# A change to a kernel

A Trainium2 kernel in raw Bass. Each change is traced through the code before it is run; then its result is given, and at the end why.

## The inputs

From the reference program:

~~~python
kernel_name = 'mk_gnn_preln_d4_gnn_r32_41ba97'
~~~

The reference program's inputs, by name, type and shape:

~~~text
x: float32 [3125, 128]
src: int32 [103125]
dst: int32 [103125]
edge_attr_64: float32 [103125, 64]
edge_type_100: int32 [103125]
L0_gnn_msg_w1: float32 [192, 128]
L0_gnn_msg_b1: float32 [128]
L0_gnn_msg_w2: float32 [128, 128]
L0_gnn_msg_b2: float32 [128]
L0_gnn_upd_w1: float32 [256, 128]
L0_gnn_upd_b1: float32 [128]
L0_gnn_upd_w2: float32 [128, 128]
L0_gnn_upd_b2: float32 [128]
L1_gnn_W: float32 [128, 128]
L1_gnn_attn: float32 [256]
L1_gnn_rel_emb: float32 [100, 1]
L2_gnn_W: float32 [128, 128]
L2_gnn_b: float32 [128]
L3_gnn_W_self: float32 [128, 128]
L3_gnn_b_self: float32 [128]
L3_gnn_W_neigh: float32 [128, 128]
L3_gnn_b_neigh: float32 [128]
~~~

## The kernel

This version passes the check below. Parts that the changes do not touch are left out, as marked.

~~~python
from contextlib import ExitStack
import concourse.bass as bass
# ... lines 3 to 8 stand in the diff
AX = mybir.AxisListType
ds = bass.ds
P = 128
D = 128
N = 3125
NT = -(-N // P)
NP = NT * P
NR = N - (NT - 1) * P
ED = 64
E = 103125
EC = -(-E // P)
ER = E - (P - 1) * EC
NREL = 100
BINS = NT * NT
ROW = 68
CH = 13
# ... lines 25 to 38 stand in the diff
    def __call__(self, ins):
        ins.then_inc(self.sem, 1)
        self.count += 1
        self.eng.wait_ge(self.sem, self.count if self.i is None else self.i * self.per + self.count)
# ... lines 43 to 48 left out
        self.count = self.base + total * self.per
        return done
def build(nc, x, src, dst, ea, et, w1, b1, w2, b2, u1, c1, u2, c2,
          W1, attn, rel, W2, bb2, Ws, bs, Wn, bn, out):
    sortd = nc.dram_tensor("sorted_rows", [TT * P, ROW], F32, kind=INTERNAL).ap()
    ar = nc.dram_tensor("count_matrices", [(NT + 1) * P * NT, 2 * P], F32, kind=INTERNAL).ap()
# ... lines 55 to 57 left out
    with ExitStack() as top:
        def tsb(name, shape, dt=F32):
            return top.enter_context(nc.sbuf_tensor(name, shape, dt))
        def sem(name):
            return top.enter_context(nc.semaphore(name))
        X = tsb("X", [P, NT, D])
        H = tsb("H", [P, NT, D])
        HT = tsb("HT", [P, NP])
        ident = tsb("ident", [P, P])
        iota128 = tsb("iota128", [P, P])
        stats = tsb("stats", [P, NT, 6])
        mv = tsb("mv", [P, NT, 2])
        rstd = tsb("rstd", [P, NT])
        nbias = tsb("nbias", [P, NT])
        eps = tsb("eps", [P, 1])
        ones = tsb("ones", [P, P])
        DEG = tsb("DEG", [P, NT])
        wl = {}
        for name in ("w1a", "w2", "u1a", "u1b", "u2", "W1", "W2", "WsT", "WnT"):
            wl[name] = tsb("sb_" + name, [P, P])
        w1b = tsb("sb_w1b", [ED, D])
        brow = {}
# ... lines 80 to 83 left out
        def msb(name, shape, dt=F32):
            return mid.enter_context(nc.sbuf_tensor(name, shape, dt))
        table = msb("table", [P, 4, TCOL])
# ... lines 87 to 136 stand in the diff
                def _(dve):
                    for c, (a, b) in enumerate(CUTS[0::2]):
                        nc.vector.tensor_copy(AGT[:, a:b], num[:, 2 * c, 0:b - a])
                @block.scalar
                def _(act):
                    for c, (a, b) in enumerate(CUTS[1::2]):
                        nc.scalar.activation(AGT[:, a:b], num[:, 2 * c + 1, 0:b - a], ACT.Copy)
        with ExitStack() as ctx:
            wraw = [ctx.enter_context(nc.sbuf_tensor("wraw%d" % k, [P, P], F32)) for k in range(2)]
            tp = ctx.enter_context(nc.psum_tensor("ld_tp", [P, 2, BANK], F32))
            s_ld = sem("loads")
            s_ms = sem("memsets")
            s_x = sem("x_padding")
            s_id = sem("identity")
            s_t = sem("w_transposed")
# ... lines 152 to 166 left out
            def _(pool):
                nc.gpsimd.iota(iota128[:], pattern=[[1, P]], base=0, channel_multiplier=0,
                               allow_small_or_imprecise_dtypes=True)
                nc.gpsimd.memset(ident[:], 0.0).then_inc(s_ms, 1)
                pool.wait_ge(s_ms, 1)
                nc.gpsimd.affine_select(out=ident[:], in_=ident[:], compare_op=ALU.not_equal, fill=1.0, base=0,
                                        pattern=[[-1, P]], channel_multiplier=1).then_inc(s_id, 1)
            @block.vector
            def _(dve):
                nc.vector.memset(X[:], 0.0).then_inc(s_x, 1)
# ... lines 177 to 179 left out
                for k, name in enumerate(("WsT", "WnT")):
                    dve.wait_ge(s_t, k + 1)
                    nc.vector.tensor_copy(wl[name][:], tp[:, k, 0:P])
            @block.tensor
            def _(pe):
                pe.wait_ge(s_id, 1)
# ... lines 186 to 192 stand in the diff
            raw = sb("raw", [P, 3, EC], I32)
            hi = sb("hi", [P, 2, EC], I32)
            lo = sb("lo", [P, 3, EC])
            tile = sb("tile", [P, 2, EC])
# ... lines 197 to 205 left out
            with ExitStack() as ctx:
                SUB = 62
                ohd = ctx.enter_context(nc.sbuf_tensor("ohd", [P, 2, SUB, NT], F16))
                ohs = ctx.enter_context(nc.sbuf_tensor("ohs", [P, 2, SUB, NT], F16))
# ... lines 210 to 212 left out
                cnt = ctx.enter_context(nc.sbuf_tensor("cnt", [NT, 8, NT], F32))
                cnti = ctx.enter_context(nc.sbuf_tensor("cnti", [NT, 2, NT], I32))
# ... lines 215 to 251 left out
                def _(act):
                    act.wait_ge(s_z, 2)
                    z = G * 2
                    sv = sortd.rearrange("(n p k) w -> n p (k w)", p=P, k=z)
                    with act.Fori(0, TT // z) as n:
                        act.dma_start(sv[ds(n, 1)].squeeze(0), zrow[:].rearrange("p k w -> p (k w)")).then_inc(s_zd, 16)
                    act.wait_ge(s_zd, 16 * (TT // z))
# ... lines 259 to 283 left out
                def _(dve):
# ... lines 285 to 296 left out
                    for n in range(EC // SUB):
# ... lines 298 to 304 left out
                        ins.then_inc(s_oh, 1)
                    dve.wait_ge(s_mm, EC // SUB)
                    link(nc.vector.tensor_copy(cnt[:, 0:2, :], hist[:, :, 0:NT]))
                    link(nc.vector.tensor_tensor(cnt[:, 2, :], cnt[:, 0, :], cnt[:, 1, :], ALU.add))
                    link(nc.vector.tensor_scalar(cnt[:, 2, :], cnt[:, 2, :], float(P - 1), float(P), ALU.add, ALU.max))
                    link(nc.vector.tensor_copy(cnti[:, 0, :], cnt[:, 2, :]))
# ... lines 311 to 322 stand in the diff
                        for j in range(TCOL):
                            link(nc.vector.tensor_scalar(junk[:], incb[:], kidx[:, k, j:j + 1], None, ALU.is_le,
                                                         ALU.add, accum_out=table[:, k, j:j + 1]))
                    link(nc.vector.tensor_tensor(table[:, 0, :], table[:, 0, :], table[:, 1, :], ALU.is_equal))
# ... lines 327 to 341 left out
                def _(pe):
                    for n in range(EC // SUB):
                        pe.wait_ge(s_oh, n + 1)
                        for c in range(SUB):
                            a = n * SUB + c
                            last = nc.tensor.matmul(hist[:, a % 2, 0:NT], ohs[:, n % 2, c, :], ohd[:, n % 2, c, :],
# ... lines 348 to 361 left out
                def _(pe):
                    for k in range(4):
                        last = nc.tensor.transpose(tp[:, k, :], table[:, k, :], ident[:])
                    last.then_inc(s_t, 1)
                @block.vector
                def _(dve):
                    dve.wait_ge(s_t, 1)
                    nc.vector.tensor_copy(tT[:], tp[:]).then_inc(s_c, 1)
                    dve.wait_ge(s_b, 80)
                    nc.vector.tensor_copy(tilei[:], tf[:])
# ... lines 372 to 380 left out
            with ExitStack() as ctx:
                rows = ctx.enter_context(nc.sbuf_tensor("rows", [P, 2, CH, ROW], F32))
# ... lines 383 to 406 left out
                    def load(i, h, first):
                        if not first:
                            sp.wait_ge(s_sc[h], i * (16 * CH))
                        c0 = (i * 2 + h) * CH
                        sp.dma_start(rows[0:P - 1, h, :, 0:ED],
                                     ea[0:(P - 1) * EC, :].rearrange("(p c) d -> p c d", c=EC)[:, ds(c0, CH), :]).then_inc(s_row[h], 16)
# ... lines 413 to 514 left out
                def _(pool):
                    def step(i):
                        for h in range(2):
# ... lines 518 to 520 left out
                            for c in range(CH):
                                pool.wait_ge(s_int, i * (2 * CH) + h * CH + c + 1)
                                pool.sem_inc(s_go, 1)
                                pool.indirect_dma_start(
                                    sortd, bass.IndirectOffsetOnAxis(ap=posi[:, h, c:c + 1], axis=0),
                                    rows[:, h, c, :], None).then_inc(s_sc[h], 16)
                    step(0)
                    with pool.Fori(1, NCH // 2) as i:
                        step(i)
                    for h in range(2):
                        pool.wait_ge(s_sc[h], 16 * CH * (NCH // 2))
# ... lines 532 to 711 stand in the diff
            AG = ctx.enter_context(nc.sbuf_tensor("AG", [P, NP], F32))
            Y2 = ctx.enter_context(nc.sbuf_tensor("Y2", [P, 2, BANK], F32))
            c02 = ctx.enter_context(nc.sbuf_tensor("c02", [P, 1], F32))
            tp = ctx.enter_context(nc.psum_tensor("u_tp", [P, 2, BANK], F32))
            tr = ctx.enter_context(nc.psum_tensor("u_tr", [1, 2, BANK], F32))
            mm = ctx.enter_context(nc.psum_tensor("u_mm", [P, 2, BANK], F32))
            po = ctx.enter_context(nc.psum_tensor("u_po", [P, 2, BANK], F32))
            s_t = sem("u_transposed")
            s_tc = sem("u_transposed_copied")
            s_a = sem("u_aggregate")
            s_ac = sem("u_aggregate_copied")
            s_h = sem("u_hidden")
            s_y = sem("u_hidden_02")
            s_hc = sem("u_hidden_done")
            s_o = sem("u_out")
            s_x = sem("u_x")
            s_c = sem("u_bias_02")
# ... lines 729 to 731 left out
            def _(pe):
                def turn(c):
# ... lines 734 to 748 left out
                def hidden(c):
                    a, b = CUTS[c]
                    nc.tensor.matmul(mm[:, 1, 0:b - a], wl["u1a"][:], HT[:, a:b], start=True, stop=False)
                    pe.wait_ge(s_ac, c + 1)
                    nc.tensor.matmul(mm[:, 1, 0:b - a], wl["u1b"][:], AG[:, a:b], start=False, stop=True).then_inc(s_h, 1)
# ... lines 754 to 769 left out
            def _(act):
                nc.scalar.activation(c02[:], c1col[:], ACT.Copy, scale=0.2).then_inc(s_c, 1)
                act.wait_ge(s_c, 1)
                for c, (a, b) in enumerate(CUTS):
# ... lines 774 to 776 left out
                    nc.scalar.activation(Y2[:, c % 2, 0:b - a], mm[:, 1, 0:b - a], ACT.Identity, scale=0.2,
                                         bias=c02[:, 0:1]).then_inc(s_y, 1)
            @block.vector
            def _(dve):
                def copy(c):
                    a, b = CUTS[c]
                    dve.wait_ge(s_t, c + 1)
                    nc.vector.tensor_copy(ST[:, a:b], tp[:, c % 2, 0:b - a])
                    nc.vector.tensor_copy(OD[:, a:b], tr[:, c % 2, 0:b - a]).then_inc(s_tc, 1)
                copy(0)
                for c, (a, b) in enumerate(CUTS):
                    if c + 1 < NC:
                        copy(c + 1)
                    dve.wait_ge(s_y, c + 1)
                    nc.vector.scalar_tensor_tensor(ST[:, a:b], mm[:, 1, 0:b - a], c1col[:, 0:1], Y2[:, c % 2, 0:b - a],
                                                   ALU.add, ALU.max).then_inc(s_hc, 1)
                    for t in range(a // P, b // P):
# ... lines 794 to 800 stand in the diff
            ss = lay.enter_context(nc.sbuf_tensor("ss", [P, 3, NT], F32))
            sd = lay.enter_context(nc.sbuf_tensor("sd", [P, NT], F32))
            mn = lay.enter_context(nc.sbuf_tensor("mn", [P, 2], F32))
            MX = lay.enter_context(nc.sbuf_tensor("MX", [P, NP], F32))
            DG = lay.enter_context(nc.sbuf_tensor("DG", [P, NP], F32))
            with ExitStack() as ctx:
                WT = ctx.enter_context(nc.sbuf_tensor("WT", [P, P], F32))
                at = ctx.enter_context(nc.sbuf_tensor("at", [P, 2], F32))
                wa = ctx.enter_context(nc.sbuf_tensor("wa", [P, 2], F32))
                m1 = ctx.enter_context(nc.sbuf_tensor("m1", [P, 1], F32))
                m2 = ctx.enter_context(nc.sbuf_tensor("m2", [1, 1], F32))
                tp = ctx.enter_context(nc.psum_tensor("s_tp", [P, BANK], F32))
                pw = ctx.enter_context(nc.psum_tensor("s_pw", [P, BANK], F32))
                pss = ctx.enter_context(nc.psum_tensor("s_pss", [P, BANK // 2, 2], F32))
                pt = ctx.enter_context(nc.psum_tensor("s_pt", [1, BANK], F32))
                pb = ctx.enter_context(nc.psum_tensor("s_pb", [P, BANK], F32))
# ... lines 817 to 819 left out
                s_ch = sem("a_chain")
                block = ctx.enter_context(nc.Block())
                @block.sync
                def _(sp):
                    with nc.allow_non_contiguous_dma(reason="the attention vector as two columns"):
                        sp.dma_start(at[:], attn.rearrange("(a d) -> d a", a=2)).then_inc(s_ld, 16)
                    sp.wait_ge(s_ld, 16)
# ... lines 827 to 871 left out
                    def load(s, h):
                        a, b = HALF[h]
                        sp.dma_start(ab[:, a:b, :], arv[ds(s, 1), :, a:b, 0:P].squeeze(0)).then_inc(s_ld[h], 16)
# ... lines 875 to 896 left out
                def _(pool):
                    def step(s, first):
                        for h, (a, b) in enumerate(HALF):
                            pool.wait_ge(s_ld[h], s * 16 + 16)
                            if not first:
                                pool.wait_ge(s_dg, s * 2 + h - 1)
                            nc.gpsimd.tensor_tensor(DGv[:, a:b, :], DGv[:, a:b, :], ab[:, a:b, :], ALU.add).then_inc(s_dg, 1)
                    step(0, True)
                    with pool.Fori(1, NT) as s:
                        step(s, False)
# ... lines 907 to 955 left out
                def _(sp):
                    sp.wait_ge(s_mc, 1)
                    sp.dma_start(nodes_row.rearrange("a (t p) -> (a t) p", p=P), dT[:]).then_inc(s_b, 16)
                    sp.wait_ge(s_b, 16)
                    sp.dma_start(RB[:].rearrange("p a n -> p (a n)"),
                                 nodes_row.rearrange("a n -> (a n)").partition_broadcast(P)).then_inc(s_b, 16)
                    sp.wait_ge(s_b, 32)
# ... lines 963 to 992 left out
                    def load(s, h):
                        a, b = HALF[h]
                        sp.dma_start(arb[:, a:b, :, :].rearrange("p q a d -> p (q a d)"),
                                     arv[ds(s, 1), :, a:b, :].squeeze(0).rearrange("p q c -> p (q c)")).then_inc(s_ld[h], 16)
# ... lines 997 to 1044 left out
                    def step(s, first):
                        for h, (a, b) in enumerate(HALF):
                            pool.wait_ge(s_ax, s * 2 + h + 1)
                            if not first:
                                pool.wait_ge(s_dn, s * 2 + h - 1)
                            nc.gpsimd.tensor_tensor(MXv[:, a:b, :], MXv[:, a:b, :], tmp2[:, a:b, :], ALU.add).then_inc(s_dn, 1)
# ... lines 1051 to 1073 left out
            with ExitStack() as ctx:
# ... lines 1075 to 1078 left out
                s_ch = sem("q_chain")
                s_o = sem("q_out")
                s_x = sem("q_x")
                block = ctx.enter_context(nc.Block())
                @block.tensor
                def _(pe):
                    for t in range(NT):
                        last = nc.tensor.matmul(pden[:, t:t + 1], MX[:, t * P:(t + 1) * P], ones[:, 0:1], start=True, stop=True)
                    last.then_inc(s_d, 1)
                    for t in range(NT):
                        if t >= 2:
                            pe.wait_ge(s_x, t - 1)
                        nc.tensor.matmul(po[:, t % 2, 0:D], DG[:, t * P:(t + 1) * P], wl["W1"][:], start=True, stop=True).then_inc(s_o, 1)
                @block.vector
                def _(dve):
                    link = Chain(dve, s_ch)
                    dve.wait_ge(s_d, 1)
                    link(nc.vector.tensor_scalar(rden[:], pden[:, 0:NT], 1e-30, None, ALU.max))
                    link(nc.vector.reciprocal(rden[:], rden[:]))
                    for t in range(NT):
# ... lines 1099 to 1105 stand in the diff
                ab = ctx.enter_context(nc.sbuf_tensor("ab" + tag, [P, R, NT, P], F32))
                hw = ctx.enter_context(nc.sbuf_tensor("hw" + tag, [P, R, D], F32))
                num = ctx.enter_context(nc.psum_tensor("num" + tag, [P, len(CUTS), BANK], F32))
                s_ld = [sem("g_load%d_" % r + tag) for r in range(R)]
                s_w = sem("g_stationary" + tag)
# ... lines 1111 to 1113 left out
                with nc.Block() as block:
                    @block.sync
                    def _(sp):
                        def load(s, r):
                            sp.dma_start(ab[:, r, :, :], arv[ds(s, 1), :, :, 0:P].squeeze(0)).then_inc(s_ld[r], 16)
# ... lines 1119 to 1154 left out
        with ExitStack() as lay:
# ... lines 1156 to 1164 left out
                def _(dve):
                    link = Chain(dve, s_ch)
                    link(nc.vector.tensor_scalar(dinv[:, 2, :], DEG[:], 1.0, None, ALU.add))
                    link(nc.vector.reciprocal(dinv[:, 1, :], dinv[:, 2, :]))
                    dve.wait_ge(s_a, 1)
                    nc.vector.reciprocal(dinv[:, 0, :], dinv[:, 2, :])
                @block.scalar
                def _(act):
                    act.wait_ge(s_ch, 2)
                    nc.scalar.activation(dinv[:, 2, :], dinv[:, 2, :], ACT.Sqrt).then_inc(s_a, 1)
                @block.sync
                def _(sp):
                    sp.dma_start(bbc[:], bb2.partition_broadcast(P)).then_inc(s_l, 16)
                    sp.wait_ge(s_l, 16)
            gather_product("2", dinv[:, 0, :], AGT)
            with ExitStack() as ctx:
# ... lines 1181 to 1194 left out
                def _(pe):
                    for t in range(NT):
                        if t >= 2:
                            pe.wait_ge(s_z, t - 1)
                        nc.tensor.matmul(pb[:, t % 2, 0:D], HT[:, t * P:(t + 1) * P], wl["W2"][:], start=True, stop=True)
                        nc.tensor.matmul(pa[:, t % 2, 0:D], AGT[:, t * P:(t + 1) * P], wl["W2"][:], start=True,
                                         stop=True).then_inc(s_p, 1)
                @block.scalar
                def _(act):
                    for t in range(NT):
# ... lines 1205 to 1207 left out
                        nc.scalar.activation(Y[:, t % 2, :], pb[:, t % 2, 0:D], ACT.Copy, scale=dinv[:, 1, t:t + 1]).then_inc(s_y, 1)
# ... lines 1209 to 1211 left out
                def _(dve):
                    link = Chain(dve, s_ch)
                    for t in range(NT):
                        dve.wait_ge(s_y, t + 1)
                        nc.vector.scalar_tensor_tensor(Z[:, t, :], pa[:, t % 2, 0:D], dinv[:, 0, t:t + 1], Y[:, t % 2, :],
                                                       ALU.mult, ALU.add).then_inc(s_z, 1)
# ... lines 1218 to 1221 left out
                    link(nc.vector.scalar_tensor_tensor(Q[:], Q[:], 2.0, Q[:], ALU.add, ALU.mult))
                    link(nc.vector.tensor_tensor(Z[:], Z[:], Q[:], ALU.mult))
                    link(nc.vector.tensor_scalar(Q[:], Q[:], 2.0, None, ALU.add))
# ... lines 1225 to 1231 stand in the diff
                Z = ctx.enter_context(nc.sbuf_tensor("Z3", [P, 2, D], F32))
                rdeg = ctx.enter_context(nc.sbuf_tensor("rdeg", [P, NT], F32))
                pa = ctx.enter_context(nc.psum_tensor("pa3", [P, 2, BANK], F32))
                pb = ctx.enter_context(nc.psum_tensor("pb3", [P, 2, BANK], F32))
                s_ch = sem("f_chain")
                s_r = sem("f_degree")
                s_p = sem("f_products")
                s_y = sem("f_neighbours")
                s_z = sem("f_sum")
                s_x = sem("f_x")
# ... lines 1242 to 1253 left out
                def _(act):
                    act.wait_ge(s_r, 1)
                    for t in range(NT):
                        act.wait_ge(s_p, t + 1)
                        if t >= 2:
                            act.wait_ge(s_z, t - 1)
                        nc.scalar.activation(Y[:, t % 2, :], pb[:, t % 2, 0:D], ACT.Copy, scale=rdeg[:, t:t + 1]).then_inc(s_y, 1)
# ... lines 1261 to 1298 left out
~~~

## The check

Each version is built for the chip and then run in the instruction-level simulator with its race detector on. The run must end, and the outputs must be finite and agree with the reference within bounds. A version can fail by a data race, a semaphore race, a deadlock, NaN or inf, wrong values, a read of memory that it has not written, or a refusal by the build. The simulator fills memory that was never written with NaN and refuses most reads of bytes that still belong to an earlier tile.

## Change 1, to the kernel above

~~~diff
--- before.py
+++ after.py
@@ -3,6 +3,7 @@
 from concourse import mybir
 F32 = mybir.dt.float32
 F16 = mybir.dt.float16
+BF16 = mybir.dt.bfloat16
 I32 = mybir.dt.int32
 ALU = mybir.AluOpType
 ACT = mybir.ActivationFunctionType
@@ -25,14 +26,17 @@
 NCH = EC // CH
 assert EC % (2 * CH) == 0
 G = 4
-STEPS = -(-(EC + BINS) // G)
-TT = STEPS * G
+RING = 4
+LOOPS = -(-(EC + BINS + NT * (G - 1)) // (G * RING))
+TT = LOOPS * RING * G
 TCOL = -(-TT // P)
 DUMMY = NT * P * NT
 EPS = 1e-5
 BANK = 512
 CUTS = [(a, min(a + BANK, NP)) for a in range(0, NP, BANK)]
 INTERNAL = "Internal"
+def back(i, k, n):
+    return (i + (k - n) // RING if (k - n) // RING else i), (k - n) % RING
 class Chain:
     def __init__(self, eng, sem):
         self.eng, self.sem, self.count, self.i, self.per = eng, sem, 0, None, 0
@@ -87,50 +91,47 @@
         tilei = msb("tilei", [1, 3, TT], I32)
         keep = msb("keep", [P, TT])
         S = msb("S", [P, NT + 1, D + 1])
-        def layernorm(tag, weights=None):
+        s_ln = {name: sem("ln_" + name) for name in ("stats", "root", "h", "turned", "copied", "chain")}
+        NQ = -(-NT // 4)
+        def layernorm(r):
             with ExitStack() as ctx:
-                tp = ctx.enter_context(nc.psum_tensor("ln_tp" + tag, [P, 2, BANK], F32))
-                s_st = sem("ln_stats" + tag)
-                s_var = sem("ln_var" + tag)
-                s_h = sem("ln_h" + tag)
-                s_t = sem("ln_t" + tag)
-                s_c = sem("ln_c" + tag)
-                s_ch = sem("ln_chain" + tag)
+                tp = ctx.enter_context(nc.psum_tensor("ln_tp%d" % r, [P, 2, BANK], F32))
                 block = ctx.enter_context(nc.Block())
                 @block.vector
                 def _(dve):
-                    link = Chain(dve, s_ch)
+                    link = Chain(dve, s_ln["chain"])
+                    link.count = 2 * r
                     for t in range(NT):
                         last = nc.vector.bn_stats(stats[:, t, :], X[:, t, :])
                     link(last)
                     for t in range(NT):
                         last = nc.vector.bn_aggr(mv[:, t, :], stats[:, t, :])
-                    last.then_inc(s_st, 1)
-                    dve.wait_ge(s_var, 1)
+                    last.then_inc(s_ln["stats"], 1)
+                    dve.wait_ge(s_ln["root"], r + 1)
                     link(nc.vector.reciprocal(rstd[:], rstd[:]))
                     nc.vector.scalar_tensor_tensor(nbias[:], mv[:, :, 0], -1.0, rstd[:],
-                                                   ALU.mult, ALU.mult).then_inc(s_st, 1)
-                    for g in range(0, NT, 4):
-                        k = min(4, NT - g)
-                        dve.wait_ge(s_t, g // 4 + 1)
-                        nc.vector.tensor_copy(HT[:, g * P:(g + k) * P], tp[:, g // 4 % 2, 0:k * P]).then_inc(s_c, 1)
+                                                   ALU.mult, ALU.mult).then_inc(s_ln["stats"], 1)
+                    for g in range(NQ):
+                        k = min(4, NT - 4 * g)
+                        dve.wait_ge(s_ln["turned"], r * NQ + g + 1)
+                        nc.vector.tensor_copy(HT[:, 4 * g * P:(4 * g + k) * P], tp[:, g % 2, 0:k * P]).then_inc(s_ln["copied"], 1)
                 @block.scalar
                 def _(act):
-                    act.wait_ge(s_st, 1)
-                    nc.scalar.activation(rstd[:], mv[:, :, 1], ACT.Sqrt, bias=eps[:, 0:1]).then_inc(s_var, 1)
-                    act.wait_ge(s_st, 2)
+                    act.wait_ge(s_ln["stats"], 2 * r + 1)
+                    nc.scalar.activation(rstd[:], mv[:, :, 1], ACT.Sqrt, bias=eps[:, 0:1]).then_inc(s_ln["root"], 1)
+                    act.wait_ge(s_ln["stats"], 2 * r + 2)
                     for t in range(NT):
                         nc.scalar.activation(H[:, t, :], X[:, t, :], ACT.Relu, bias=nbias[:, t:t + 1],
-                                             scale=rstd[:, t:t + 1]).then_inc(s_h, 1)
+                                             scale=rstd[:, t:t + 1]).then_inc(s_ln["h"], 1)
                 @block.tensor
                 def _(pe):
                     for t in range(NT):
-                        pe.wait_ge(s_h, t + 1)
+                        pe.wait_ge(s_ln["h"], r * NT + t + 1)
                         if t % 4 == 0 and t >= 8:
-                            pe.wait_ge(s_c, t // 4 - 1)
+                            pe.wait_ge(s_ln["copied"], r * NQ + t // 4 - 1)
                         last = nc.tensor.transpose(tp[:, t // 4 % 2, (t % 4) * P:(t % 4 + 1) * P], H[:, t, :], ident[:])
                         if t % 4 == 3 or t == NT - 1:
-                            last.then_inc(s_t, 1)
+                            last.then_inc(s_ln["turned"], 1)
         def evacuate(tag, num, AGT):
             with nc.Block() as block:
                 @block.vector
@@ -186,7 +187,7 @@
                 pe.wait_ge(s_ld, 16 * 19)
                 for k in range(2):
                     nc.tensor.transpose(tp[:, k, 0:P], wraw[k][:], ident[:]).then_inc(s_t, 1)
-        layernorm("0")
+        layernorm(0)
         with ExitStack() as srt:
             def sb(name, shape, dt=F32):
                 return srt.enter_context(nc.sbuf_tensor(name, shape, dt))
@@ -311,12 +312,16 @@
                     link(nc.vector.tensor_single_scalar(cnti[:, 1, :], cnti[:, 0, :], 7, ALU.logical_shift_right))
                     link(nc.vector.tensor_copy(cnt[:, 2, :], cnti[:, 1, :]))
                     link(nc.vector.tensor_tensor_scan(cnt[:, 3, :], ones[0:NT, 0:NT], cnt[:, 2, :], 0.0, ALU.mult, ALU.add))
-                    nc.vector.tensor_copy(cnt[:, 7, 0:1], cnt[:, 3, NT - 1:NT]).then_inc(s_rt, 1)
+                    link(nc.vector.tensor_scalar(cnt[:, 7, 2:3], cnt[:, 3, NT - 1:NT], float(G - 1), None, ALU.add))
+                    link(nc.vector.tensor_copy(cnti[:, 0, 0:1], cnt[:, 7, 2:3]))
+                    link(nc.vector.tensor_single_scalar(cnti[:, 1, 0:1], cnti[:, 0, 0:1], -G, ALU.bitwise_and))
+                    nc.vector.tensor_copy(cnt[:, 7, 0:1], cnti[:, 1, 0:1]).then_inc(s_rt, 1)
                     dve.wait_ge(s_pre, 1)
                     link(nc.vector.tensor_copy(cnt[:, 7, 1:2], pre[:, 0:1]))
                     link(nc.vector.tensor_scalar(cnt[:, 6, :], cnt[:, 3, :], cnt[:, 7, 1:2], None, ALU.add))
                     link(nc.vector.tensor_tensor(cnt[:, 3, :], cnt[:, 6, :], cnt[:, 2, :], ALU.subtract))
                     link(nc.vector.tensor_scalar(cnt[:, 4, :], cnt[:, 3, :], float(P), None, ALU.mult))
+                    link(nc.vector.tensor_tensor(cnt[:, 6, NT - 1:NT], cnt[:, 7, 0:1], cnt[:, 7, 1:2], ALU.add))
                     nc.vector.tensor_tensor(cnt[:, 5, :], cnt[:, 4, :], cnt[:, 0, :], ALU.add).then_inc(s_st, 1)
                     dve.wait_ge(s_bo, 80)
                     for k in range(3):
@@ -532,180 +537,258 @@
         with ExitStack() as ctx:
             def sb(name, shape, dt=F32):
                 return ctx.enter_context(nc.sbuf_tensor(name, shape, dt))
-            NB = 2
-            PN = sb("PN", [P, NT + 1, D])
-            rt = sb("rt", [P, NB, G, ROW])
-            mov = sb("mov", [P, 4, 3 * P + 1])
-            ohs = sb("ohs_e", [P, 4, P])
-            eT = sb("eT", [ED, 4, P])
-            dT = sb("dT", [P, 4, P])
-            y02 = sb("y02", [P, 4, P])
-            acc = sb("acc", [P, 4, 2 * P])
-            pq = ctx.enter_context(nc.psum_tensor("pq", [P, 2, 4, P], F32))
-            px = ctx.enter_context(nc.psum_tensor("px", [P, 2, BANK], F32))
-            pm = ctx.enter_context(nc.psum_tensor("pm", [P, 2, BANK], F32))
+            def pb(name, shape, dt=F32):
+                return ctx.enter_context(nc.psum_tensor(name, shape, dt))
+            PN = sb("PN", [P, NT + 1, 3, D], BF16)
+            pr = sb("pr", [P, 2, 2, D])
+            iota16 = sb("iota16", [P, P], BF16)
+            ident16 = sb("ident16", [P, P], BF16)
+            rt = sb("rt", [P, RING, G, ROW])
+            ohd = sb("ohd_e", [P, RING, G, P], BF16)
+            ohw = sb("ohw_e", [P, RING, G, P])
+            ohs = sb("ohs_e", [P, RING, G, P])
+            ohs16 = sb("ohs16_e", [P, RING, G, P], BF16)
+            dT = sb("dT", [P, 2, G, P], BF16)
+            eT = sb("eT", [ED, 2, G, P])
+            y02 = sb("y02", [P, 2, G, P])
+            hid = sb("hid", [P, 2, G, D + 1])
+            acc = sb("acc", [P, G, 2 * P])
+            pdt = pb("pdt", [P, 2 * G, P], BF16)
+            pet = pb("pet", [P, G, P])
+            px = pb("px", [P, 2, G, P])
+            pm = pb("pm", [P, 2, 2, 2 * P])
+            ps = pb("ps", [P, 2, BANK])
             s_pn = sem("e_pn")
             s_pc = sem("e_pn_copied")
-            s_rt = [sem("e_rows_a"), sem("e_rows_b")]
-            s_oh = sem("e_onehots")
-            s_tp = sem("e_transposed")
-            s_tc = sem("e_transposes_copied")
+            s_pr = sem("e_pn_parts")
+            s_k = sem("e_constants")
+            s_rt = [sem("e_rows%d" % r) for r in range(RING)]
+            s_od = sem("e_dst_onehots")
+            s_os = sem("e_src_onehots")
+            s_o16 = sem("e_src_onehots16")
+            s_td = sem("e_dst_turned")
+            s_te = sem("e_features_turned")
+            s_cd = sem("e_dst_copied")
+            s_ce = sem("e_features_copied")
             s_x = sem("e_hidden")
             s_y = sem("e_hidden_02")
             s_g = sem("e_leaky")
-            s_m = sem("e_products")
+            s_m = sem("e_pair_products")
             s_acc = sem("e_accumulated")
-            s_w = [sem("e_written%d" % k) for k in range(4)]
-            s_one = sem("e_ones")
-            s_sa = sem("e_sums")
+            s_sp = sem("e_group_sums")
+            s_sa = sem("e_sums_added")
+            s_w = [sem("e_written%d" % k) for k in range(G)]
+            s_ro = sem("e_rows_out")
             block = ctx.enter_context(nc.Block())
-            assert STEPS % NB == 0
-            LOOPS = STEPS // NB
-            K = NB * G
             sv = sortd.rearrange("(n j p) w -> n p j w", p=P, j=G)
+            GROUPS = LOOPS * RING
             @block.sync
             def _(sp):
-                def load(n, b):
-                    sp.dma_start(rt[:, b, :, :], sv[ds(n, 1)].squeeze(0)).then_inc(s_rt[b], 16)
-                def step(i, last):
-                    for k in range(K):
-                        n = i * K + k
-                        row = nc.sync.value_load(tilei[0:1, 2, ds(n, 1)], min_val=0, max_val=DUMMY + 3)
-                        sp.wait_ge(s_acc, n + 1)
-                        sp.dma_start(ar[ds(row, P, NT), :], acc[:, k % 4, :]).then_inc(s_w[k % 4], 16)
-                        if k % G == G - 1 and not last:
-                            load(i * NB + NB + k // G, k // G)
-                for b in range(NB):
-                    load(b, b)
+                def load(n, r):
+                    sp.dma_start(rt[:, r, :, :], sv[ds(n, 1)].squeeze(0)).then_inc(s_rt[r], 16)
+                def step(i, k, more):
+                    n = i * RING + k
+                    rows = [nc.sync.value_load(tilei[0:1, 2, ds(n * G + j, 1)], min_val=0, max_val=DUMMY + 3) for j in range(G)]
+                    for j in range(G):
+                        sp.wait_ge(s_acc, n * G + j + 1)
+                        sp.dma_start(ar[ds(rows[j], P, NT), :], acc[:, j, :]).then_inc(s_w[j], 16)
+                    if more:
+                        sp.wait_ge(s_ro, n + 1)
+                        load(n + RING, k)
+                for r in range(RING):
+                    load(r, r)
                 with sp.Fori(0, LOOPS - 1) as i:
-                    step(i, False)
-                step(LOOPS - 1, True)
-                for k in range(4):
-                    sp.wait_ge(s_w[k], 16 * TT // 4)
+                    for k in range(RING):
+                        step(i, k, True)
+                for k in range(RING):
+                    step(LOOPS - 1, k, False)
+                for k in range(G):
+                    sp.wait_ge(s_w[k], 16 * TT // G)
+            @block.gpsimd
+            def _(pool):
+                def step(i, k, first):
+                    n = i * RING + k
+                    pool.wait_ge(s_rt[k], i * 16 + 16)
+                    if not first:
+                        pool.wait_ge(s_m, 2 * (n - RING) + 2)
+                        pool.wait_ge(s_o16, n - RING + 1)
+                    for j in range(G):
+                        last = nc.gpsimd.tensor_scalar(ohs[:, k, j, :], iota128[:], rt[:, k, j, ED + 1:ED + 2], None, ALU.is_equal)
+                    last.then_inc(s_os, 1)
+                    pool.wait_ge(s_os, n + 1)
+                    pool.sem_inc(s_ro, 1)
+                for k in range(RING):
+                    step(0, k, True)
+                with pool.Fori(1, LOOPS) as i:
+                    for k in range(RING):
+                        step(i, k, False)
             @block.scalar
             def _(act):
-                def step(i, first):
-                    for k in range(K):
-                        n = i * K + k
-                        act.wait_ge(s_tp, n + 1)
-                        if not (first and k < 4):
-                            act.wait_ge(s_x, n - 3)
-                        nc.scalar.activation(dT[:, k % 4, :], pq[:, k % 2, 0, :], ACT.Copy)
-                        nc.scalar.activation(eT[:, k % 4, :], pq[0:ED, k % 2, 1, :], ACT.Copy).then_inc(s_tc, 1)
-                        if first and k == 0:
-                            continue
-                        half(i, k - 1)
-                def half(i, k):
-                    n = i * K + k
+                def copies(i, k, first):
+                    n = i * RING + k
+                    if not (first and k < 2):
+                        act.wait_ge(s_x, n - 1)
+                    act.wait_ge(s_td, n + 1)
+                    nc.scalar.activation(dT[:, k % 2, :, :], pdt[:, 0:G, :], ACT.Copy).then_inc(s_cd, 1)
+                    act.wait_ge(s_te, n + 1)
+                    nc.scalar.activation(eT[:, k % 2, :, :], pet[0:ED, :, :], ACT.Copy).then_inc(s_ce, 1)
+                    if not first:
+                        act.wait_ge(s_m, 2 * (n - RING) + 2)
+                    act.wait_ge(s_os, n + 1)
+                    nc.scalar.activation(ohs16[:, k, :, :], ohs[:, k, :, :], ACT.Copy).then_inc(s_o16, 1)
+                def scaled(i, k, first):
+                    n = i * RING + k
                     act.wait_ge(s_x, n + 1)
-                    nc.scalar.activation(y02[:, k % 4, :], px[:, k % 2, 0:D], ACT.Copy, scale=0.2).then_inc(s_y, 1)
-                step(0, True)
+                    if not (first and k < 2):
+                        act.wait_ge(s_g, n - 1)
+                    nc.scalar.activation(y02[:, k % 2, :, :], px[:, k % 2, :, :], ACT.Copy, scale=0.2).then_inc(s_y, 1)
+                def step(i, k, first):
+                    copies(i, k, first)
+                    if not (first and k < 1):
+                        scaled(i, k - 1, first)
+                for k in range(RING):
+                    step(0, k, True)
                 with act.Fori(1, LOOPS) as i:
-                    step(i, False)
-                half(LOOPS - 1, K - 1)
+                    for k in range(RING):
+                        step(i, k, False)
+                scaled(LOOPS - 1, RING - 1, False)
             @block.tensor
             def _(pe):
                 for t in range(NT):
                     if t >= 2:
                         pe.wait_ge(s_pc, t - 1)
-                    nc.tensor.matmul(px[:, t % 2, 0:D], HT[:, t * P:(t + 1) * P], wl["w1a"][:], start=True, stop=False)
-                    nc.tensor.matmul(px[:, t % 2, 0:D], ones[0:1, :], brow["b1"][:], start=False, stop=True).then_inc(s_pn, 1)
-                pe.wait_ge(s_pc, NT + 1)
-                def transposes(i, k, first):
-                    n = i * K + k
-                    pe.wait_ge(s_oh, n + 1)
-                    if not (first and k < 2):
-                        pe.wait_ge(s_tc, n - 1)
-                    nc.tensor.transpose(pq[:, k % 2, 0, :], mov[:, k % 4, D + 1:2 * D + 1], ident[:])
-                    nc.tensor.transpose(pq[0:ED, k % 2, 1, :], rt[:, k // G, k % G, 0:ED], ident[:]).then_inc(s_tp, 1)
-                def hidden(i, k, dt, first):
-                    n = i * K + k
-                    pe.wait_ge(s_tc, n + 1)
+                    nc.tensor.matmul(px[:, t % 2, 0, :], HT[:, t * P:(t + 1) * P], wl["w1a"][:], start=True, stop=False)
+                    nc.tensor.matmul(px[:, t % 2, 0, :], ones[0:1, :], brow["b1"][:], start=False, stop=True).then_inc(s_pn, 1)
+                pe.wait_ge(s_k, 1)
+                def turn(i, k, first):
+                    n = i * RING + k
+                    pe.wait_ge(s_od, n + 1)
+                    if not (first and k < 1):
+                        pe.wait_ge(s_cd, n)
+                    for j in range(G):
+                        last = nc.tensor.transpose(pdt[:, j, :], ohd[:, k, j, :], ident16[:])
+                    last.then_inc(s_td, 1)
+                    if not (first and k < 1):
+                        pe.wait_ge(s_ce, n)
+                    for j in range(G):
+                        last = nc.tensor.transpose(pet[0:ED, j, :], rt[:, k, j, 0:ED], ident[:])
+                    last.then_inc(s_te, 1)
+                def hidden(i, k, first):
+                    n = i * RING + k
+                    dt = [nc.tensor.value_load(tilei[0:1, 0, ds(n * G + j, 1)], min_val=0, max_val=NT) for j in range(G)]
+                    pe.wait_ge(s_cd, n + 1)
+                    pe.wait_ge(s_ce, n + 1)
                     if not (first and k < 2):
                         pe.wait_ge(s_g, n - 1)
-                    nc.tensor.matmul(px[:, k % 2, 0:D], eT[:, k % 4, :], w1b[:], start=True, stop=False)
-                    nc.tensor.matmul(px[:, k % 2, 0:D], dT[:, k % 4, :], PN[:, ds(dt, 1), :].rearrange("p a d -> p (a d)"),
-                                     start=False, stop=True).then_inc(s_x, 1)
+                    for j in range(G):
+                        nc.tensor.matmul(px[:, k % 2, j, :], eT[:, k % 2, j, :], w1b[:],
+                                         start=True, stop=False)
+                        for part in range(3):
+                            last = nc.tensor.matmul(px[:, k % 2, j, :], dT[:, k % 2, j, :],
+                                                    PN[:, ds(dt[j], 1), part, :].squeeze(1), start=False, stop=(part == 2))
+                    last.then_inc(s_x, 1)
                 def products(i, k, first):
-                    n = i * K + k
+                    n = i * RING + k
                     pe.wait_ge(s_g, n + 1)
+                    pe.wait_ge(s_o16, n + 1)
                     if not (first and k < 2):
-                        pe.wait_ge(s_acc, n - 1)
-                    nc.tensor.matmul(pm[:, k % 2, 0:3 * P + 1], ohs[:, k % 4, :], mov[:, k % 4, :], start=True,
-                                     stop=True).then_inc(s_m, 1)
-                def step(i, first):
-                    for k in range(K):
-                        transposes(i, k, first)
-                        if not (first and k < 1):
-                            kk = k - 1
-                            dt = nc.tensor.value_load(tilei[0:1, 0, ds(i * K + kk, 1)], min_val=0, max_val=NT)
-                            hidden(i, kk, dt, first)
-                        if not (first and k < 2):
-                            products(i, k - 2, first)
-                step(0, True)
+                        pe.wait_ge(s_sa, n - 1)
+                    for j in range(G):
+                        q = j // 2
+                        if j % 2 == 0 and not (first and k < 1):
+                            pe.wait_ge(s_acc, (n - 1) * G + 2 * q + 2)
+                        nc.tensor.matmul(pm[:, q, j % 2, 0:P], ohs16[:, k, j, :], ohd[:, k, j, :], start=True, stop=True)
+                        last = nc.tensor.matmul(pm[:, q, j % 2, P:2 * P], ohs[:, k, j, :], ohw[:, k, j, :], start=True, stop=True)
+                        if j % 2:
+                            last.then_inc(s_m, 1)
+                    for j in range(G):
+                        last = nc.tensor.matmul(ps[:, k % 2, 0:D + 1], ohs[:, k, j, :], hid[:, k % 2, j, :],
+                                                start=(j == 0), stop=(j == G - 1))
+                    last.then_inc(s_sp, 1)
+                def step(i, k, first):
+                    turn(i, k, first)
+                    if not (first and k < 1):
+                        hidden(*back(i, k, 1), first)
+                    if not (first and k < 2):
+                        products(*back(i, k, 2), first)
+                for k in range(RING):
+                    step(0, k, True)
                 with pe.Fori(1, LOOPS) as i:
-                    step(i, False)
-                dt = nc.tensor.value_load(tilei[0:1, 0, TT - 1:TT], min_val=0, max_val=NT)
-                hidden(LOOPS - 1, K - 1, dt, False)
-                products(LOOPS - 1, K - 2, False)
-                products(LOOPS - 1, K - 1, False)
+                    for k in range(RING):
+                        step(i, k, False)
+                hidden(LOOPS - 1, RING - 1, False)
+                products(LOOPS - 1, RING - 2, False)
+                products(LOOPS - 1, RING - 1, False)
             @block.vector
             def _(dve):
+                nc.vector.tensor_copy(iota16[:], iota128[:])
+                nc.vector.tensor_copy(ident16[:], ident[:])
+                nc.vector.memset(acc[:], 0.0)
+                nc.vector.memset(hid[:], 1.0)
+                link = Chain(dve, s_pr)
                 for t in range(NT):
                     dve.wait_ge(s_pn, t + 1)
-                    nc.vector.tensor_copy(PN[:, t, :], px[:, t % 2, 0:D]).then_inc(s_pc, 1)
-                nc.vector.memset(PN[:, NT, :], 0.0).then_inc(s_pc, 1)
-                nc.vector.memset(acc[:], 0.0).then_inc(s_one, 1)
-                nc.vector.memset(mov[:], 1.0).then_inc(s_one, 1)
-                dve.wait_ge(s_one, 2)
+                    v = px[:, t % 2, 0, :]
+                    link(nc.vector.tensor_copy(PN[:, t, 0, :], v))
+                    link(nc.vector.tensor_tensor(pr[:, t % 2, 0, :], v, PN[:, t, 0, :], ALU.subtract))
+                    nc.vector.tensor_copy(PN[:, t, 1, :], pr[:, t % 2, 0, :]).then_inc(s_pc, 1)
+                    dve.wait_ge(s_pc, t + 1)
+                    nc.vector.tensor_tensor(PN[:, t, 2, :], pr[:, t % 2, 0, :], PN[:, t, 1, :], ALU.subtract)
+                link(nc.vector.memset(PN[:, NT, :, :], 0.0))
+                dve.drain().then_inc(s_k, 1)
+                dve.wait_ge(s_k, 1)
                 def onehots(i, k, first):
-                    n = i * K + k
-                    if k % G == 0:
-                        dve.wait_ge(s_rt[k // G], i * 16 + 16)
-                    if not (first and k < 4):
-                        dve.wait_ge(s_m, n - 3)
-                    r = rt[:, k // G, k % G, :]
-                    nc.vector.tensor_scalar(ohs[:, k % 4, :], iota128[:], r[:, ED + 1:ED + 2], None, ALU.is_equal)
-                    nc.vector.tensor_scalar(mov[:, k % 4, 2 * D + 1:3 * D + 1], iota128[:], r[:, ED:ED + 1],
-                                            r[:, ED + 2:ED + 3], ALU.is_equal, ALU.mult)
-                    nc.vector.tensor_scalar(mov[:, k % 4, D + 1:2 * D + 1], iota128[:], r[:, ED:ED + 1], None,
-                                            ALU.is_equal).then_inc(s_oh, 1)
+                    n = i * RING + k
+                    dve.wait_ge(s_rt[k], i * 16 + 16)
+                    if not first:
+                        dve.wait_ge(s_m, 2 * (n - RING) + 2)
+                    for j in range(G):
+                        last = nc.vector.tensor_scalar(ohd[:, k, j, :], iota16[:], rt[:, k, j, ED:ED + 1], None, ALU.is_equal)
+                    last.then_inc(s_od, 1)
+                    for j in range(G):
+                        nc.vector.tensor_scalar(ohw[:, k, j, :], iota128[:], rt[:, k, j, ED:ED + 1],
+                                                rt[:, k, j, ED + 2:ED + 3], ALU.is_equal, ALU.mult)
                 def leaky(i, k):
-                    n = i * K + k
+                    n = i * RING + k
                     dve.wait_ge(s_y, n + 1)
-                    nc.vector.tensor_tensor(mov[:, k % 4, 0:D], px[:, k % 2, 0:D], y02[:, k % 4, :], ALU.max).then_inc(s_g, 1)
-                def collect(i, k, st, first):
-                    n = i * K + k
-                    dve.wait_ge(s_m, n + 1)
-                    Sv = S[:, ds(st, 1), :].rearrange("p a d -> p (a d)")
+                    nc.vector.tensor_tensor(hid[:, k % 2, :, 0:D], px[:, k % 2, :, :], y02[:, k % 2, :, :], ALU.max).then_inc(s_g, 1)
+                def collect(i, k, first):
+                    n = i * RING + k
+                    st = nc.vector.value_load(tilei[0:1, 1, ds(n * G, 1)], min_val=0, max_val=NT)
+                    for j in range(G):
+                        if j % 2 == 0:
+                            dve.wait_ge(s_m, 2 * n + j // 2 + 1)
+                        if not (first and k < 1):
+                            dve.wait_ge(s_w[j], n * 16)
+                        if not (first and k < 1 and j < 1):
+                            dve.wait_ge(s_acc, n * G + j)
+                        at = n * G + j
+                        nc.vector.scalar_tensor_tensor(acc[:, j, :], acc[:, (j - 1) % G, :],
+                                                       keep[:, at:at + 1] if isinstance(at, int) else keep[:, ds(at, 1)],
+                                                       pm[:, j // 2, j % 2, :], ALU.mult, ALU.add).then_inc(s_acc, 1)
+                    dve.wait_ge(s_sp, n + 1)
                     if not (first and k < 1):
                         dve.wait_ge(s_sa, n)
-                    nc.vector.tensor_tensor(Sv, Sv, pm[:, k % 2, 0:D + 1], ALU.add).then_inc(s_sa, 1)
-                    if not (first and k < 4):
-                        dve.wait_ge(s_w[k % 4], i * 32 + (k // 4) * 16)
+                    Sv = S[:, ds(st, 1), :].squeeze(1)
+                    nc.vector.tensor_tensor(Sv, Sv, ps[:, k % 2, 0:D + 1], ALU.add).then_inc(s_sa, 1)
+                def step(i, k, first, last):
+                    if not last:
+                        onehots(*back(i, k, -1), first and k + 1 < RING)
                     if not (first and k < 1):
-                        dve.wait_ge(s_acc, n)
-                    nc.vector.scalar_tensor_tensor(acc[:, k % 4, :], acc[:, (k - 1) % 4, :], keep_at(i, k),
-                                                   pm[:, k % 2, D + 1:3 * D + 1], ALU.mult, ALU.add).then_inc(s_acc, 1)
-                def keep_at(i, k):
-                    n = i * K + k
-                    return keep[:, n:n + 1] if isinstance(n, int) else keep[:, ds(n, 1)]
-                def step(i, first):
-                    for k in range(K):
-                        onehots(i, k, first)
-                        if not (first and k < 2):
-                            leaky(i, k - 2)
-                        if not (first and k < 3):
-                            st = nc.vector.value_load(tilei[0:1, 1, ds(i * K + k - 3, 1)], min_val=0, max_val=NT)
-                            collect(i, k - 3, st, first)
-                step(0, True)
-                with dve.Fori(1, LOOPS) as i:
-                    step(i, False)
-                for k in (K - 2, K - 1):
-                    leaky(LOOPS - 1, k)
-                for k in (K - 3, K - 2, K - 1):
-                    st = nc.vector.value_load(tilei[0:1, 1, TT - K + k:TT - K + k + 1], min_val=0, max_val=NT)
-                    collect(LOOPS - 1, k, st, False)
+                        leaky(*back(i, k, 1))
+                    if not (first and k < 2):
+                        collect(*back(i, k, 2), first)
+                onehots(0, 0, True)
+                for k in range(RING):
+                    step(0, k, True, False)
+                with dve.Fori(1, LOOPS - 1) as i:
+                    for k in range(RING):
+                        step(i, k, False, False)
+                for k in range(RING):
+                    step(LOOPS - 1, k, False, k == RING - 1)
+                leaky(LOOPS - 1, RING - 1)
+                collect(LOOPS - 1, RING - 2, False)
+                collect(LOOPS - 1, RING - 1, False)
         with ExitStack() as ctx:
             ST = ctx.enter_context(nc.sbuf_tensor("ST", [P, NP], F32))
             OD = ctx.enter_context(nc.sbuf_tensor("OD", [1, NP], F32))
@@ -794,7 +877,7 @@
                         dve.wait_ge(s_o, t + 1)
                         nc.vector.tensor_tensor(X[:, t, :], X[:, t, :], po[:, t % 2, 0:D], ALU.add).then_inc(s_x, 1)
         mid.close()
-        layernorm("1")
+        layernorm(1)
         arv = ar.rearrange("(s p q) c -> s p q c", p=P, q=NT)
         HALF = [(0, 12), (12, NT)]
         with ExitStack() as lay:
@@ -1099,7 +1182,7 @@
                         dve.wait_ge(s_o, t + 1)
                         nc.vector.scalar_tensor_tensor(X[:, t, :], po[:, t % 2, 0:D], rden[:, t:t + 1], X[:, t, :],
                                                        ALU.mult, ALU.add).then_inc(s_x, 1)
-        layernorm("2")
+        layernorm(2)
         def gather_product(tag, scale, AGT):
             with ExitStack() as ctx:
                 R = 5
@@ -1225,7 +1308,7 @@
                     link(nc.vector.reciprocal(Q[:], Q[:]))
                     link(nc.vector.tensor_tensor(Z[:], Z[:], Q[:], ALU.mult))
                     nc.vector.tensor_tensor(X[:], X[:], Z[:], ALU.add)
-            layernorm("3")
+            layernorm(3)
             gather_product("3", None, AGT)
             with ExitStack() as ctx:
                 Y = ctx.enter_context(nc.sbuf_tensor("Y3", [P, 2, D], F32))
~~~

### Trace

1. The diff, hunk by hunk.
- `BF16` is added.
- `RING`, `LOOPS`, `TT` and `back` replace `STEPS`.
- `layernorm(r)` shares six semaphores over four calls.
- The count chain rounds each source tile's total up to `G` in `cnt[:, 7, 0:1]` and patches `cnt[:, 6, NT - 1:NT]`.
- The edge stage is rewritten: ring buffers `rt`, `ohd`, `ohw`, `ohs`, `ohs16`; PSUM `pdt`, `pet`, `px`, `pm`, `ps`; a new gpsimd stream; and new semaphores.
- The remaining hunks rename the layernorm calls.

2. Sizes. EC = 806, BINS = 625 and NT*(G-1) = 75, so the sum is 1506. LOOPS = ceil(1506/16) = 95, TT = 1520 and TCOL = 12. The zeroing loop uses z = 8, and 1520/8 = 190 exactly. `sv` has 380 groups, and `load(n + RING, k)` reaches at most 93*4+3+4 = 379. No index leaves the tensor.

3. PSUM. `pdt` is 8*128*2 = 2048 bytes, one bank; `pet` is one bank; `px`, `pm` and `ps` are two each. The total is 8 banks, exactly the core's PSUM. The edge stage's SBUF buffers total about 70 KB a partition beside roughly 85 KB of outer tensors, far below the limit.

4. Layernorm. Each call makes two `link` increments, and `link.count = 2 * r` starts the wait at the right value. `stats` gains 2 per call and the waits are `2 * r + 1` and `2 * r + 2`. `root` gains 1, `h` gains NT = 25, `turned` and `copied` gain NQ = 7. For r = 1, t = 8 the wait on `copied` is 7 + 1, which is group 0's copy. The counts agree.

5. Counting. Do the rounding inputs settle first? `cnt[:, 7, 2:3]`, `cnti[:, 0, 0:1]` and `cnti[:, 1, 0:1]` are each linked, and the last copy signals `s_rt`. With total 58, (58+3) & -4 = 60. `cnt[:, 6, NT - 1:NT]` is rewritten after the linked subtraction that read the old value, and is itself linked before `s_st`. Each source tile therefore starts on a group of four, which justifies one `st` per group. The consumers of `cnt[:, 6]` and the contents of `zrow` are left out.

6. PN setup. `link` orders PN part 0 and `pr`; `s_pc` orders part 1 before part 2. PE reuses a `px` bank only after `s_pc >= t - 1`, which follows both reads of that bank. `dve.drain().then_inc(s_k, 1)` precedes PE's loop, so `ident16` and PN are complete. The matmuls pair bf16 with bf16 and fp32 with fp32, and the bf16 transpose writes a bf16 PSUM tensor.

7. Double buffers in the loop.
- `pdt`: PE waits `s_cd >= n` before turning group n.
- `pet`: the same with `s_ce`.
- `px[k % 2]`: PE waits `s_g >= n - 1`, so group n-2's leaky is done, and that follows the scalar read through `s_y`.
- `dT` and `eT`: scalar waits `s_x >= n - 1`.
- `hid[k % 2]`: vector writes group n after collect(n-2), which waited `s_sp >= n - 1`.
- `ps[k % 2]`: PE waits `s_sa >= n - 1`.
- `pm[q]`: PE waits `s_acc >= (n - 1) * G + 2 * q + 2`.
All these close on the quoted waits.

8. Ring slots of the vector one-hots. `ohd` and `ohw` for group n are written after `s_m >= 2 * (n - RING) + 2`. Their last readers are the turn and the `pm` matmuls, the last of which carries that increment. TensorE completes matmuls in program order, so the slot is free. `ohs16` is last read by `pm` as well, and closes the same way.

9. Ring slots of `ohs`. The gpsimd stream writes `ohs[:, k, j, :]` after:
- `pool.wait_ge(s_rt[k], i * 16 + 16)`
- `pool.wait_ge(s_m, 2 * (n - RING) + 2)`
- `pool.wait_ge(s_o16, n - RING + 1)`

Is `ohs` also last read before `s_m`? In `products` the j = 3 `pm` matmul increments `s_m`, and only then does PE issue `matmul(ps[:, k % 2, 0:D + 1], ohs[:, k, j, :], hid[:, k % 2, j, :], ...)` for four j, ending in `last.then_inc(s_sp, 1)`. These four also read `ohs`. The value of `s_m` says nothing about them.

10. First trip: n = 4, k = 0, i = 1. Pool needs `s_rt[0] >= 32`, `s_m >= 2` and `s_o16 >= 1`. `s_m` reaches 2 before PE's `ps` matmuls of group 0. `s_o16` reaches 1 with scalar's copy of group 0, earlier still. Could the load supply the order? `sp` loads group 4 after `s_acc >= 4` and `s_ro >= 1`. Vector raises `s_acc` to 4 at the j = 3 accumulation, which waited `s_m >= 2` and `s_acc >= 3`; the line `dve.wait_ge(s_sp, n + 1)` comes after it. `s_ro` is raised by pool itself after its own group 0.

So the whole path runs PE `s_m`, vector `s_acc`, sync load, `s_rt`, pool write, and `s_sp` is nowhere on it.

11. Does any other edge help? Pool's earlier instructions (groups 1 to 3) wait only for their loads and for Pool's own `s_os`. Vector does wait `s_sp` before onehots(4), but pool waits on nothing that vector raises after that. PE's in-order completion runs forward only, from earlier matmuls to later ones. Thus pool's write of slot 0 and PE's reads of slot 0 by the group-0 `ps` matmuls are unordered. The same holds at a middle trip, n = 200 against group 196, and at the last, n = 379 against group 375. The Trainium skill's overview of the architecture says engines run in parallel and synchronise only through semaphores.

12. Could time hide it? The load takes around 2 µs after `s_acc`, while four short matmuls probably end earlier, so values may come out right. That is latency, not an order.

13. Remaining places. `rt` reload: pool's reads are covered by `s_ro`, vector's by `s_acc` in its FIFO queue, and PE's transposes by `s_m` through `s_acc`. `acc[:, j]` reuse waits `s_w[j] >= n * 16`. A turn through the pipeline (PE step n needs copies(n-1), which needs hidden(n-3)) shows no cycle; vector's onehots(n+1) needs collect(n-3), done a step earlier.

14. Weighing. Space, counts and progress hold. One fault is found: `ohs` is refilled on a semaphore raised before its last readers. It is present in the ordering on every schedule from group 4 on, so a detector that goes by order should report it there. Some doubt remains if overlap in time alone were checked, and about the negative `bitwise_and` immediate. The forecast is a data race.

Verdict before the run: it fails with a data race (chance of passing: 14 in 100).

### Result

The version failed with a data race.

~~~text
RaceCondition: Single-core race (core 0)
WRITE(ohs_e) without proper synchronization with prior op READ(ohs_e) which is PE instruction #4181, but this WRITE is only synchronized with PE instructions through #4180.
Prior Instruction I-4088 :  PE Matmult out=[dt.float32@ps_set:[[1024, 128], [1, 129]]] in=[dt.float32@hid_set:[[1032, 128], [1, 129]], dt.float32@ohs_e_set:[[2048, 128], [1, 128]]] start_tensor_calc=True stop_tensor_calc=False tile_size=(128, 128) tile_position=(0, 0) 
Current Instruction I-3537 :  PL TensorScalarPtr wait:S[e_src_onehots16]>=R[Pool_tmp_3534] out=[dt.float32@ohs_e_set:[[2048, 128], [1, 128]]] in=[dt.float32@iota128_set:[[128, 128], [1, 128]], dt.float32@rt_set+65:[[1088, 128], [1, 1]]] op0=AluOpType.is_equal reverse0=False op1=AluOpType.bypass reverse1=False apply_transpose=False is_tensor_scalar_addr=False is_scalar_tensor_tensor=False is_tensor_tensor_scan=False negate_second_output=False 
~~~

## Trying a fix

Step 9 found this fault. The Pool write of `ohs_e` is the gpsimd refill, and PE #4181 is the first `ps` matmul, reading `ohs` and `hid`. Order through #4180 ends at the last `pm` matmul, which raises `s_m`. The refill must wait for `s_sp`, which the fourth `ps` matmul raises.

~~~diff
--- before.py
+++ after.py
@@ -611,5 +611,5 @@
                     pool.wait_ge(s_rt[k], i * 16 + 16)
                     if not first:
-                        pool.wait_ge(s_m, 2 * (n - RING) + 2)
+                        pool.wait_ge(s_sp, n - RING + 1)
                         pool.wait_ge(s_o16, n - RING + 1)
                     for j in range(G):
~~~

Group n - RING raises `s_sp` to n - RING + 1 after its last `ps` matmul, and PE order covers the earlier `pm` reads; `s_o16` still covers the scalar read. No cycle appears: products(n - 4) needs one-hots, copies and sums of older groups only. `s_sp` has one producer, so its counts stay ordered. The remaining risk is a hidden fault in left-out rounding or table lines, or wrong values; a pass is likelier. Chance of passing: 83 in 100.

The patched version passed the check.

The pass confirms that waiting for the sum matmuls orders Pool's refill; the patched version was not run on a chip. The patch cures the fault and keeps the change whole. Dropping Pool's wait on `s_m` loses no order, since the `ps` matmuls follow the `pm` ones on PE. It gives up only refilling `ohs` while those sums still read it. The try's "must wait for `s_sp`" is too strict for Pool's own wait: a wait on `s_sp` in the sync stream before `load(n + RING, k)` would order the refill too, through `s_rt`. That was not run.

## Why change 1 failed

The rule that decides the case is the overview page's: engines run in parallel and synchronise only through semaphores. An increment releases a buffer only for readers at or before it. Before the change `ohs` had one reader, the `pm` matmul, which itself carried `s_m`.

On a chip the order is equally missing, but the roughly 2 µs load stands between; whether PE ever reads an `ohs` slot already overwritten was not run.

The trace in hindsight. Steps 9 to 11 decided it, and they hold. Step 13's words "vector's onehots(n+1) needs collect(n-3)" hold through the load of group n+1, which waits for the accumulations of group n-3; the vector stream's own wait there is on `s_m`. Step 12's matmul time is a guess and decided nothing. Step 5 left `zrow` and the consumers of `cnt[:, 6]` open as unprinted; the pass found no wrong value there. The doubt about the negative `bitwise_and` immediate is settled for build and simulator: the patched version keeps that line and passed. The doubt about a detector that goes only by overlap in time is settled too: the message speaks of synchronisation. The trace named no second fault, and the pass showed none.

To carry over. When a buffer gains a reader issued after the increment that releases it, as the `ps` matmuls here read `ohs` after `s_m`, check that the refill is ordered after the very last reader, by a wait on that reader's increment or on one ordered after it.
